# Input load order on the sync queue, and the score path of the two graph-attention layers

A Trainium2 kernel in raw Bass, reviewed for correctness before it was run.

## The reference

~~~python
import numpy as np
import jax
import jax.numpy as jnp
def _softmax(x, axis=-1):
    return jax.nn.softmax(x, axis=axis)
def _gelu(x):
    return jax.nn.gelu(x, approximate=True)
def _silu(x):
    return jax.nn.silu(x)
def _sigmoid(x):
    return jax.nn.sigmoid(x)
def _layernorm(x, axis=-1, eps=1e-05):
    m = jnp.mean(x, axis=axis, keepdims=True)
    v = jnp.var(x, axis=axis, keepdims=True)
    return (x - m) / jnp.sqrt(v + eps)
def _scatter_add(tgt, idx, src, axis=0):
    return tgt.at[idx].add(src)
def _segment_sum(src, seg, n):
    return jax.ops.segment_sum(src, seg, n)
kernel_name = 'mk_adj_resnorm_d4_adj_r2_a56669'
def setup_inputs(seed: int=0):
    np.random.seed(seed)
    _w = jnp.asarray
    def _rec_inputs():
        import jax
        import jax.numpy as jnp
        _gk = jax.random.key(seed)
        x = -0.0005207 + 1.001 * jax.random.normal(jax.random.fold_in(_gk, 1), (16, 512, 128), jnp.float32)
        _a = jax.random.bernoulli(jax.random.fold_in(_gk, 2), 0.015625, (16, 512, 512))
        _a = jnp.logical_or(_a, jnp.swapaxes(_a, -1, -2))
        _a = jnp.logical_or(_a, jnp.eye(512, dtype=bool))
        adj = _a.astype(jnp.int32)
        return (x, adj)
    x, adj = _rec_inputs()
    def _L0_gnn_setup():
        import jax, jax.numpy as jnp
        import numpy as np
        DIM = 128
        HEADS = 8
        HEAD_DIM = DIM // HEADS
        DFF = 4 * DIM
        EPS = 1e-05
        def _layernorm(x, g, b):
            m = jnp.mean(x, axis=-1, keepdims=True)
            v = jnp.mean(jnp.square(x - m), axis=-1, keepdims=True)
            return (x - m) * jax.lax.rsqrt(v + EPS) * g + b
        key = jax.random.key(seed)
        ks = jax.random.split(key, 12)
        B, N = (8, 512)
        s = 1.0 / np.sqrt(DIM)
        x = jax.random.normal(ks[0], (B, N, DIM), dtype=jnp.float32)
        adj = jax.random.randint(ks[1], (B, N, N), 0, 2, dtype=jnp.int32)
        return {'x': x, 'adj': adj, 'Wqkv': jax.random.normal(ks[2], (3 * DIM, DIM), jnp.float32) * s, 'bqkv': jnp.zeros((3 * DIM,), jnp.float32), 'Wo': jax.random.normal(ks[3], (DIM, DIM), jnp.float32) * s, 'bo': jnp.zeros((DIM,), jnp.float32), 'ln1_g': jnp.ones((DIM,), jnp.float32), 'ln1_b': jnp.zeros((DIM,), jnp.float32), 'W1': jax.random.normal(ks[4], (DFF, DIM), jnp.float32) * s, 'b1': jnp.zeros((DFF,), jnp.float32), 'W2': jax.random.normal(ks[5], (DIM, DFF), jnp.float32) * (1.0 / np.sqrt(DFF)), 'b2': jnp.zeros((DIM,), jnp.float32), 'ln2_g': jnp.ones((DIM,), jnp.float32), 'ln2_b': jnp.zeros((DIM,), jnp.float32)}
    _L0_gnn_all = _L0_gnn_setup()
    _L0_gnn_in = {k: v for k, v in _L0_gnn_all.items() if k in ('Wqkv', 'bqkv', 'Wo', 'bo', 'ln1_g', 'ln1_b', 'W1', 'b1', 'W2', 'b2', 'ln2_g', 'ln2_b')}
    del _L0_gnn_all
    def _L1_gnn_setup():
        import jax, jax.numpy as jnp
        import numpy as np
        B, N, D_IN, D_OUT, R = (8, 1024, 128, 128, 4)
        key = jax.random.key(seed)
        k1, k2, k3, k4 = jax.random.split(key, 4)
        x = jax.random.normal(k1, (B, N, D_IN), dtype=jnp.float32)
        adj = jnp.zeros((1,), dtype=jnp.float32)
        relation = jax.random.randint(k2, (B, N, N), 0, R + 1, dtype=jnp.int32)
        weight = jax.random.normal(k3, (R, D_IN, D_OUT), dtype=jnp.float32) * 0.05
        bias = jax.random.normal(k4, (D_OUT,), dtype=jnp.float32) * 0.05
        return {'x': x, 'adj': adj, 'relation': relation, 'weight': weight, 'bias': bias}
    _L1_gnn_all = _L1_gnn_setup()
    _L1_gnn_in = {k: v for k, v in _L1_gnn_all.items() if k in ('adj', 'weight', 'bias')}
    del _L1_gnn_all
    def _L2_gnn_setup():
        import jax, jax.numpy as jnp
        import numpy as np
        NEG_INF = -9000000000000000.0
        ALPHA = 0.2
        key = jax.random.key(seed)
        k1, k2, k3, k4 = jax.random.split(key, 4)
        B, N, Fin, Fout = (8, 1024, 128, 128)
        h = jax.random.normal(k1, (B, N, Fin), dtype=jnp.float32)
        adj = jax.random.randint(k2, (B, N, N), 0, 2, dtype=jnp.int32)
        W = jax.random.normal(k3, (Fin, Fout), dtype=jnp.float32) * 0.05
        a = jax.random.normal(k4, (2 * Fout, 1), dtype=jnp.float32) * 0.05
        return {'h': h, 'adj': adj, 'W': W, 'a': a}
    _L2_gnn_all = _L2_gnn_setup()
    _L2_gnn_in = {k: v for k, v in _L2_gnn_all.items() if k in ('W', 'a')}
    del _L2_gnn_all
    def _L3_gnn_setup():
        import jax, jax.numpy as jnp
        import numpy as np
        B, N, C_IN, H, C_OUT = (8, 512, 128, 4, 128)
        C = C_OUT // H
        ALPHA = 0.2
        NEG_INF = -9000000000000000.0
        key = jax.random.key(seed)
        k1, k2, k3, k4, k5 = jax.random.split(key, 5)
        node_feats = jax.random.normal(k1, (B, N, C_IN), dtype=jnp.float32)
        adj_matrix = jax.random.randint(k2, (B, N, N), 0, 2, dtype=jnp.int32)
        eye = jnp.eye(N, dtype=jnp.int32)[None]
        adj_matrix = jnp.maximum(adj_matrix, eye)
        def xavier(k, shape, fan_in, fan_out, gain=1.414):
            lim = gain * np.sqrt(6.0 / (fan_in + fan_out))
            return jax.random.uniform(k, shape, jnp.float32, -lim, lim)
        W = xavier(k3, (C_OUT, C_IN), C_IN, C_OUT)
        b = jnp.zeros((C_OUT,), dtype=jnp.float32)
        a = xavier(k4, (H, 2 * C), 2 * C, H)
        return {'node_feats': node_feats, 'adj_matrix': adj_matrix, 'W': W, 'b': b, 'a': a}
    _L3_gnn_all = _L3_gnn_setup()
    _L3_gnn_in = {k: v for k, v in _L3_gnn_all.items() if k in ('W', 'b', 'a')}
    del _L3_gnn_all
    return {'x': x, 'adj': adj, 'L0_gnn_Wqkv': _L0_gnn_in['Wqkv'], 'L0_gnn_bqkv': _L0_gnn_in['bqkv'], 'L0_gnn_Wo': _L0_gnn_in['Wo'], 'L0_gnn_bo': _L0_gnn_in['bo'], 'L0_gnn_ln1_g': _L0_gnn_in['ln1_g'], 'L0_gnn_ln1_b': _L0_gnn_in['ln1_b'], 'L0_gnn_W1': _L0_gnn_in['W1'], 'L0_gnn_b1': _L0_gnn_in['b1'], 'L0_gnn_W2': _L0_gnn_in['W2'], 'L0_gnn_b2': _L0_gnn_in['b2'], 'L0_gnn_ln2_g': _L0_gnn_in['ln2_g'], 'L0_gnn_ln2_b': _L0_gnn_in['ln2_b'], 'L1_gnn_adj': _L1_gnn_in['adj'], 'L1_gnn_weight': _L1_gnn_in['weight'], 'L1_gnn_bias': _L1_gnn_in['bias'], 'L2_gnn_W': _L2_gnn_in['W'], 'L2_gnn_a': _L2_gnn_in['a'], 'L3_gnn_W': _L3_gnn_in['W'], 'L3_gnn_b': _L3_gnn_in['b'], 'L3_gnn_a': _L3_gnn_in['a']}
def reference(x, adj, L0_gnn_Wqkv, L0_gnn_bqkv, L0_gnn_Wo, L0_gnn_bo, L0_gnn_ln1_g, L0_gnn_ln1_b, L0_gnn_W1, L0_gnn_b1, L0_gnn_W2, L0_gnn_b2, L0_gnn_ln2_g, L0_gnn_ln2_b, L1_gnn_adj, L1_gnn_weight, L1_gnn_bias, L2_gnn_W, L2_gnn_a, L3_gnn_W, L3_gnn_b, L3_gnn_a):
    import jax
    import jax.numpy as jnp
    def _L0_gnn_ref(x, adj, Wqkv, bqkv, Wo, bo, ln1_g, ln1_b, W1, b1, W2, b2, ln2_g, ln2_b):
        import jax, jax.numpy as jnp
        import numpy as np
        DIM = 128
        HEADS = 8
        HEAD_DIM = DIM // HEADS
        DFF = 4 * DIM
        EPS = 1e-05
        def _layernorm(x, g, b):
            m = jnp.mean(x, axis=-1, keepdims=True)
            v = jnp.mean(jnp.square(x - m), axis=-1, keepdims=True)
            return (x - m) * jax.lax.rsqrt(v + EPS) * g + b
        B, N, _ = x.shape
        eye = jnp.eye(N, dtype=bool)[None]
        allowed = (adj > 0) | (jnp.swapaxes(adj, 1, 2) > 0) | eye
        qkv = x @ Wqkv.T + bqkv
        q, k, v = jnp.split(qkv, 3, axis=-1)
        def heads(t):
            return t.reshape(B, N, HEADS, HEAD_DIM).transpose(0, 2, 1, 3)
        q, k, v = (heads(q), heads(k), heads(v))
        scale = 1.0 / np.sqrt(HEAD_DIM)
        scores = jnp.einsum('bhqd,bhkd->bhqk', q * scale, k)
        scores = jnp.where(allowed[:, None], scores, -jnp.inf)
        attn = jax.nn.softmax(scores, axis=-1)
        ctx = jnp.einsum('bhqk,bhkd->bhqd', attn, v)
        ctx = ctx.transpose(0, 2, 1, 3).reshape(B, N, DIM)
        attn_out = ctx @ Wo.T + bo
        x = _layernorm(x + attn_out, ln1_g, ln1_b)
        ff = jax.nn.relu(x @ W1.T + b1) @ W2.T + b2
        x = _layernorm(x + ff, ln2_g, ln2_b)
        return x
    def _L1_gnn_ref(x, adj, relation, weight, bias):
        import jax, jax.numpy as jnp
        import numpy as np
        B, N, D_IN, D_OUT, R = (8, 1024, 128, 128, 4)
        rel_ids = jnp.arange(1, weight.shape[0] + 1, dtype=relation.dtype)
        masks = (relation[None] == rel_ids[:, None, None, None]).astype(x.dtype)
        h = jnp.einsum('rbnm,bmd->rbnd', masks, x)
        y = jnp.einsum('rbnd,rdo->bno', h, weight)
        return y + bias
    def _L2_gnn_ref(h, adj, W, a):
        import jax, jax.numpy as jnp
        import numpy as np
        NEG_INF = -9000000000000000.0
        ALPHA = 0.2
        Fout = W.shape[1]
        Wh = jnp.matmul(h, W)
        a1 = a[:Fout, 0]
        a2 = a[Fout:, 0]
        s1 = jnp.einsum('bnf,f->bn', Wh, a1)
        s2 = jnp.einsum('bnf,f->bn', Wh, a2)
        e = jax.nn.leaky_relu(s1[:, :, None] + s2[:, None, :], negative_slope=ALPHA)
        attn = jnp.where(adj > 0, e, NEG_INF)
        attn = jax.nn.softmax(attn, axis=2)
        h_prime = jnp.matmul(attn, Wh)
        return h_prime
    def _L3_gnn_ref(node_feats, adj_matrix, W, b, a):
        import jax, jax.numpy as jnp
        import numpy as np
        B, N, C_IN, H, C_OUT = (8, 512, 128, 4, 128)
        C = C_OUT // H
        ALPHA = 0.2
        NEG_INF = -9000000000000000.0
        Bb, Nn, _ = node_feats.shape
        Hh, twoC = a.shape
        Cc = twoC // 2
        h = (node_feats @ W.T + b).reshape(Bb, Nn, Hh, Cc)
        a_src, a_dst = (a[:, :Cc], a[:, Cc:])
        l_src = jnp.einsum('bihc,hc->bih', h, a_src)
        l_dst = jnp.einsum('bjhc,hc->bjh', h, a_dst)
        logits = jax.nn.leaky_relu(l_src[:, :, None, :] + l_dst[:, None, :, :], ALPHA)
        logits = jnp.where(adj_matrix[..., None] == 1, logits, NEG_INF)
        probs = jax.nn.softmax(logits, axis=2)
        out = jnp.einsum('bijh,bjhc->bihc', probs, h)
        return out.reshape(Bb, Nn, Hh * Cc)
    x = _layernorm(x + _L0_gnn_ref(x, adj, L0_gnn_Wqkv, L0_gnn_bqkv, L0_gnn_Wo, L0_gnn_bo, L0_gnn_ln1_g, L0_gnn_ln1_b, L0_gnn_W1, L0_gnn_b1, L0_gnn_W2, L0_gnn_b2, L0_gnn_ln2_g, L0_gnn_ln2_b), axis=-1)
    x = _layernorm(x + _L1_gnn_ref(x, L1_gnn_adj, adj, L1_gnn_weight, L1_gnn_bias), axis=-1)
    x = _layernorm(x + _L2_gnn_ref(x, adj, L2_gnn_W, L2_gnn_a), axis=-1)
    x = _layernorm(x + _L3_gnn_ref(x, adj, L3_gnn_W, L3_gnn_b, L3_gnn_a), axis=-1)
    return x
_drawn_inputs = setup_inputs
def setup_inputs(seed=0):
    import zlib
    import numpy as np
    out = dict(_drawn_inputs(seed))
    spreads = {'L0_gnn_bqkv': (0.0, 0.1),
     'L0_gnn_bo': (0.0, 0.1),
     'L0_gnn_ln1_g': (1.0, 0.2),
     'L0_gnn_ln1_b': (0.0, 0.1),
     'L0_gnn_b1': (0.0, 0.1),
     'L0_gnn_b2': (0.0, 0.1),
     'L0_gnn_ln2_g': (1.0, 0.2),
     'L0_gnn_ln2_b': (0.0, 0.1),
     'L3_gnn_b': (0.0, 0.1)}
    factors = {'L1_gnn_bias': 3.024, 'L2_gnn_a': 3.127}
    for name, (base, spread) in spreads.items():
        noise = np.random.default_rng([zlib.crc32(name.encode()), seed]).standard_normal(out[name].shape)
        drawn = base * np.exp(spread * noise) if base else spread * noise
        out[name] = jnp.asarray(drawn.astype(out[name].dtype))
    for name, factor in factors.items():
        out[name] = (out[name] * factor).astype(out[name].dtype)
    return out
~~~

## The kernel before

This version deadlocked:

~~~text
DeadlockException: Deadlock detected!
simulate(): machine quiescent with 15 timeline(s) still parked — deadlock:
  core 0 I-1059: parked on SemWait { wait: SyncWait { sync_type: semaphore, id: 110, ant_name: Some("work_done"), wait_mode: sem_ge_reg, wait_value: None, wait_reg: Some("Activation_tmp_1056") }, receive_overhead_ns: 8 }
  core 0 I-1061: parked on DeviceAcquire { device: Engine { engine: Activation, component: WAIT_STAGE }, role: OTHER, parts: DeviceParts { mask: 65535, mode: 0 } }
  core 0 I-126: parked on SemWait { wait: SyncWait { sync_type: semaphore, id: 124, ant_name: Some("ln_var"), wait_mode: sem_ge_reg, wait_value: None, wait_reg: Some("Pool_tmp_123") }, receive_overhead_ns: 35 }
  core 0 I-128: parked on DeviceAcquire { device: Engine { engine: Pool, component: WAIT_STAGE }, role: OTHER, parts: DeviceParts { mask: 65535, mode: 0 } }
  core 0 I-1574: parked on SemWait { wait: SyncWait { sync_type: semaphore, id: 107, ant_name: Some("adj_loaded"), wait_mode: sem_ge_reg, wait_value: None, wait_reg: Some("DVE_tmp_1571") }, receive_overhead_ns: 7 }
  core 0 I-1575: parked on DeviceAcquire { device: Engine { engine: DVE, component: WAIT_STAGE }, role: OTHER, parts: DeviceParts { mask: 65535, mode: 0 } }
  core 0 I-1576: parked on DeviceAcquire { device: Engine { engine: DVE, component: WAIT_STAGE }, role: OTHER, parts: DeviceParts { mask: 65535, mode: 0 } }
[cut]
~~~

~~~python
import numpy as np
import concourse.bass as bass
from concourse import mybir
from contextlib import ExitStack
B, N, D = 16, 512, 128
P = 128
C = N // P
H0, DH = 8, 16
G0 = 2
DFF = 512
F = DFF // P
R = 4
H3, DC = 4, 32
EPS = 1e-5
ALPHA = 0.2
NEG_INF = -9000000000000000.0
NEG_L0 = -1.0e30
BIG = 3.0e38
WORK = (["q0", "q1", "k0", "k1", "v", "ctx0", "ctx1", "ctxT", "wo", "x1T"] + [f"up{f}" for f in range(F)]
        + ["down", "y0T"] + [f"yw{c}" for c in range(C)] + ["rel", "relT", "y1T", "wh", "s2", "pv2", "y2T", "h3",
                                                           "s3", "pv3"])
TILES0 = [(0, h, c) for h in range(H0) for c in range(C)]
TILES2 = [(2, 0, c) for c in range(C)]
TILES3 = [(3, h, c) for h in range(H3) for c in range(C)]
TILES = TILES0 + TILES2 + TILES3
SCORES = TILES0 + [(2, 0)] + [(3, h) for h in range(H3)]
LN = 6
def build(nc, x, xT, adj, adjT, wqT, wkT, wvT, bq, bk, bv, woT, bo, w1T, b1, w2T, b2, ln1g, ln1b, ln2g, ln2b,
          rel_w, rel_b, w2g, w2gT, a2g, w3T, w3, b3c, b3r, a3, out):
    f32, bf16, i32 = mybir.dt.float32, mybir.dt.bfloat16, mybir.dt.int32
    ALU, ACT = mybir.AluOpType, mybir.ActivationFunctionType
    with ExitStack() as ctx:
        def sb(name, shape, dt=f32):
            return ctx.enter_context(nc.sbuf_tensor(name, shape, dt))
        def sem(name):
            return ctx.enter_context(nc.semaphore(name))
        def bank(name, shape=(P, 512)):
            return ctx.enter_context(nc.psum_tensor(name, list(shape), f32))
        wq_s, wk_s = sb("wq_s", [P, G0, P]), sb("wk_s", [P, G0, P])
        bq_s, bk_s = sb("bq_s", [P, G0]), sb("bk_s", [P, G0])
        wv_s, bv_s = sb("wv_s", [P, P]), sb("bv_s", [P, P])
        wo_s, bo_s = sb("wo_s", [P, P]), sb("bo_s", [P, P])
        w1_s, b1_s = sb("w1_s", [P, DFF]), sb("b1_s", [P, F])
        w2_s, b2_s = sb("w2_s", [P, F, P]), sb("b2_s", [P, P])
        ln1g_s, ln1b_s = sb("ln1g_s", [P, P]), sb("ln1b_s", [P, P])
        ln2g_s, ln2b_s = sb("ln2g_s", [P, P]), sb("ln2b_s", [P, P])
        relw_s, relb_s = sb("relw_s", [P, R * P]), sb("relb_s", [P, 1])
        w2g_s, w2gT_s, a2_s = sb("w2g_s", [P, P]), sb("w2gT_s", [P, P]), sb("a2_s", [P, 2])
        w3T_s, w3_s = sb("w3T_s", [P, P]), sb("w3_s", [P, P])
        b3c_s, b3r_s, a3_s = sb("b3c_s", [P, 1]), sb("b3r_s", [P, P]), sb("a3_s", [P, 2 * H3])
        LOADS = [(wq_s, wqT), (wk_s, wkT), (bq_s, bq), (bk_s, bk), (wv_s, wvT), (bv_s, bv), (wo_s, woT), (bo_s, bo),
                 (w1_s, w1T), (b1_s, b1), (w2_s, w2T), (b2_s, b2), (ln1g_s, ln1g), (ln1b_s, ln1b), (ln2g_s, ln2g),
                 (ln2b_s, ln2b), (relw_s, rel_w), (relb_s, rel_b), (w2g_s, w2g), (w2gT_s, w2gT), (a2_s, a2g),
                 (w3T_s, w3T), (w3_s, w3), (b3c_s, b3c), (b3r_s, b3r), (a3_s, a3)]
        ident = sb("ident", [P, P])
        offdiag = sb("offdiag", [P, C, 512], bf16)
        half_neg = sb("half_neg", [P, C])
        b3w = sb("b3w", [P, P])
        wa_s = sb("wa_s", [P, 2 + 2 * H3])
        wd_s = sb("wd_s", [P, 1 + H3, P])
        c3 = sb("c3", [P, 2 * H3])
        c3s = sb("c3s", [P, H3])
        xT_s, x_s = sb("xT_s", [P, 512]), sb("x_s", [P, C, P])
        adj_s, adjT_s = sb("adj_s", [P, C, 512], i32), sb("adjT_s", [P, C, 512], i32)
        bias0, bias2, bias3 = (sb(f"bias{k}", [P, C, 512], bf16) for k in (0, 2, 3))
        relT = sb("relT", [P, R, C, 512], bf16)
        qT, kT = sb("qT", [P, G0, 512]), sb("kT", [P, G0, 512])
        V = sb("V", [P, C * H0, 32])
        masked = sb("masked", [P, 2, 512])
        probs = sb("probs", [P, 2, 512])
        probsT_flat = sb("probsT", [P, 2 * 4 * C * 512])
        probsT = probsT_flat.rearrange("p (u h c i) -> p u h c i", u=2, h=4, c=C)
        leaky = sb("leaky", [P, 2, 512])
        low = sb("low", [P, 2, 512])
        negmax, den, rden = (sb(n, [P, len(TILES)]) for n in ("negmax", "den", "rden"))
        ctx_s = sb("ctx_s", [P, G0, 512])
        rden0 = sb("rden0", [P, G0, C, 4])
        ctxn, ctxnT = sb("ctxn", [P, C, H0, DH]), sb("ctxnT", [P, 512])
        t_s, u_s = sb("t_s", [P, C, P]), sb("u_s", [P, C, P])
        stats, mv = sb("stats", [P, C, 6]), sb("mv", [P, C, 2])
        vare, rstd = sb("vare", [P, C]), sb("rstd", [P, C])
        x1, x1T, hT = sb("x1", [P, C, P]), sb("x1T", [P, 512]), sb("hT", [P, F, 512])
        y0T = y1T = y2T = x1T
        x2 = sb("x2", [P, C, P])
        y0 = sb("y0", [P, C, P])
        yrest = sb("yrest", [P, R * P])
        ysplit = probsT_flat[:, C * 512:C * 512 + C * 3 * R * P // 2].bitcast(bf16)\
            .rearrange("p (c s n) -> p c s n", c=C, s=3)
        adjmax = ysplit[:, :, 0, :]
        relo = pv3_s = ctxnT
        y1 = sb("y1", [P, C, P])
        wh = sb("wh", [P, C, P])
        s_c, s_low = sb("s_c", [P, C, 1 + H3]), sb("s_low", [P, C, 1 + H3])
        y2 = sb("y2", [P, C, P])
        h3 = wh
        y3 = sb("y3", [P, C, P])
        scores = [bank(f"scores_ps{k}") for k in range(2)]
        tr = [bank(f"tr_ps{k}") for k in range(2)]
        acc = bank("acc_ps")
        work = [bank(f"work_ps{k}") for k in range(3)]
        weights_loaded = sem("weights_loaded")
        pool_const, dve_const, prep_ps, prep_sb = (sem(n) for n in ("pool_const", "dve_const", "prep_ps", "prep_sb"))
        xT_loaded, x_loaded, adj_loaded = sem("xT_loaded"), sem("x_loaded"), sem("adj_loaded")
        masks_ready, x_used = sem("masks_ready"), sem("x_used")
        work_done = sem("work_done")
        work_out = [sem(f"work_out{k}") for k in range(3)]
        scores_done = sem("scores_done")
        low_done = sem("low_done")
        masked_done = sem("masked_done")
        exp_done = sem("exp_done")
        turned = sem("turned")
        probsT_act, probsT_dve = sem("probsT_act"), sem("probsT_dve")
        acc_done, acc_out = sem("acc_done"), sem("acc_out")
        ctxn_ready = sem("ctxn_ready")
        ln_var, ln_rstd, ln_out = sem("ln_var"), sem("ln_rstd"), sem("ln_out")
        yhi, ymid, ylo = sem("yhi"), sem("ymid"), sem("ylo")
        stored = sem("stored")
        dve_chain = sem("dve_chain")
        NT, NW = len(TILES), len(WORK)
        def uses(b, name):
            n = WORK.index(name)
            return work_out[n % 3], b * len(range(n % 3, NW, 3)) + n // 3
        def out_of(b, name):
            s, n = uses(b, name)
            return s, n + 1
        def before(b, total, n, slots=2):
            return b * total + max(n - slots + 1, 0)
        block = ctx.enter_context(nc.Block())
        def flat(t):
            return t.rearrange("p c d -> p (c d)")
        def chunks(t):
            return t.rearrange("p (c d) -> p c d", c=C)
        def each_chunk(row):
            return row[:].unsqueeze(1).broadcast_to([P, C, P])
        @block.sync
        def _(sp):
            for dst, src in LOADS:
                sp.dma_start(dst[:], src).then_inc(weights_loaded, 16)
            with sp.Fori(0, B) as b:
                sp.wait_ge(*uses(b, "v"))
                sp.dma_start(xT_s[:], xT[b]).then_inc(xT_loaded, 16)
                sp.wait_ge(masks_ready, b)
                sp.dma_start(adj_s[:], adj[b].rearrange("(c p) j -> p c j", p=P)).then_inc(adj_loaded, 16)
                sp.dma_start(adjT_s[:], adjT[b].rearrange("(c p) j -> p c j", p=P)).then_inc(adj_loaded, 16)
                sp.wait_ge(x_used, b)
                sp.dma_start(x_s[:], x[b].rearrange("(c p) d -> p c d", p=P)).then_inc(x_loaded, 16)
            sp.wait_ge(stored, B * 16)
        @block.gpsimd
        def _(pool):
            nc.gpsimd.memset(ident[:], 0.0).then_inc(pool_const, 1)
            nc.gpsimd.memset(offdiag[:], NEG_L0).then_inc(pool_const, 1)
            nc.gpsimd.memset(half_neg[:], -0.5).then_inc(pool_const, 1)
            pool.wait_ge(pool_const, 3)
            nc.gpsimd.affine_select(out=ident[:], in_=ident[:], compare_op=ALU.not_equal, fill=1.0, base=0,
                                    pattern=[[-1, P]], channel_multiplier=1).then_inc(pool_const, 1)
            nc.gpsimd.affine_select(out=offdiag[:], in_=offdiag[:], compare_op=ALU.not_equal, fill=0.0, base=0,
                                    pattern=[[P, C], [-1, 512]], channel_multiplier=1).then_inc(pool_const, 1)
            pool.wait_ge(pool_const, 5)
            with pool.Fori(0, B) as b:
                for n in range(LN):
                    pool.wait_ge(ln_var, b * LN + n + 1)
                    nc.gpsimd.tensor_tensor(rstd[:], vare[:], half_neg[:], ALU.pow).then_inc(ln_rstd, 1)
                pool.wait_ge(ln_out, b * LN + LN)
                pool.dma_start(out[b].rearrange("(c p) d -> p c d", p=P), y3[:]).then_inc(stored, 16)
        @block.tensor
        def _(pe):
            pe.wait_ge(weights_loaded, 16 * len(LOADS))
            pe.wait_ge(dve_const, 2)
            pe.wait_ge(pool_const, 5)
            nc.tensor.matmul(work[0][:, 0:2], w2gT_s[:], a2_s[:], start=True, stop=True)
            nc.tensor.matmul(work[0][:, 2:2 + 2 * H3], w3_s[:], a3_s[:], start=True, stop=True)
            nc.tensor.matmul(work[0][:, 16:16 + 2 * H3], b3w[:], a3_s[:], start=True, stop=True).then_inc(prep_ps, 1)
            pe.wait_ge(prep_sb, 1)
            with pe.Fori(0, B) as b:
                def begin(name):
                    pe.wait_ge(*uses(b, name))
                    return work[WORK.index(name) % 3]
                def transposes(name, src):
                    w = begin(name)
                    for c in range(C):
                        ins = nc.tensor.transpose(w[:, c * P:(c + 1) * P], src(c), ident[:])
                    ins.then_inc(work_done, 1)
                def project(name, xt, w_s):
                    w = begin(name)
                    for c in range(C):
                        ins = nc.tensor.matmul(w[:, c * P:(c + 1) * P], xt[:, c * P:(c + 1) * P], w_s,
                                               start=True, stop=True)
                    ins.then_inc(work_done, 1)
                def turn(t):
                    pe.wait_ge(exp_done, b * NT + t + 1)
                    pe.wait_ge((probsT_act, probsT_dve)[t % 2], b * (NT // 2) + t // 2)
                    for c in range(C):
                        ins = nc.tensor.transpose(tr[t % 2][:, c * P:(c + 1) * P],
                                                  probs[:, t % 2, c * P:(c + 1) * P], ident[:])
                    ins.then_inc(turned, 1)
                def probsT_full(tiles):
                    pe.wait_ge(probsT_act, b * (NT // 2) + tiles // 2)
                    pe.wait_ge(probsT_dve, b * (NT // 2) + tiles // 2)
                def pv(n, buf, tiles, value):
                    probsT_full(tiles)
                    pe.wait_ge(acc_out, b * 3 + n)
                    for c in range(C):
                        for h in range(4):
                            ins = nc.tensor.matmul(acc[32 * h:32 * h + 32, :], value(c, h), probsT[:, buf, h, c, :],
                                                   start=(c == 0), stop=(c == C - 1), tile_position=(0, 32 * h))
                    ins.then_inc(acc_done, 1)
                pe.wait_ge(xT_loaded, b * 16 + 16)
                for name, w_s, g in (("q0", wq_s, 0), ("q1", wq_s, 1), ("k0", wk_s, 0), ("k1", wk_s, 1)):
                    w = begin(name)
                    nc.tensor.matmul(w[:], w_s[:, g, :], xT_s[:], start=True, stop=True).then_inc(work_done, 1)
                project("v", xT_s, wv_s[:])
                for name in ("q0", "q1", "k0", "k1", "v"):
                    pe.wait_ge(*out_of(b, name))
                n0 = len(TILES0)
                for t in range(n0 + 1):
                    if t < n0:
                        _l, h, c = TILES0[t]
                        g, r = h // 4, 32 * (h % 4)
                        pe.wait_ge(masked_done, before(b, NT, t))
                        nc.tensor.matmul(scores[t % 2][:], qT[r:r + 32, g, c * P:(c + 1) * P], kT[r:r + 32, g, :],
                                         start=True, stop=True).then_inc(scores_done, 1)
                    if t >= 1:
                        turn(t - 1)
                    if t == n0 // 2 + 2:
                        pv(0, 0, n0 // 2, lambda c, h: V[:, c * H0 + h, :])
                pv(1, 1, n0, lambda c, h: V[:, c * H0 + 4 + h, :])
                for g in range(G0):
                    pe.wait_ge(acc_out, b * 3 + g + 1)
                    transposes(f"ctx{g}", lambda c: ctx_s[:, g, c * P:(c + 1) * P])
                pe.wait_ge(*out_of(b, "ctx0"))
                pe.wait_ge(*out_of(b, "ctx1"))
                transposes("ctxT", lambda c: ctxn[:, c, :, :].rearrange("p h d -> p (h d)"))
                pe.wait_ge(*out_of(b, "ctxT"))
                project("wo", ctxnT, wo_s[:])
                pe.wait_ge(ln_out, b * LN + 1)
                transposes("x1T", lambda c: x1[:, c, :])
                pe.wait_ge(*out_of(b, "x1T"))
                for f in range(F):
                    w = begin(f"up{f}")
                    nc.tensor.matmul(w[:], w1_s[:, f * P:(f + 1) * P], x1T[:], start=True, stop=True)\
                        .then_inc(work_done, 1)
                for f in range(F):
                    pe.wait_ge(*out_of(b, f"up{f}"))
                w = begin("down")
                for c in range(C):
                    for f in range(F):
                        ins = nc.tensor.matmul(w[:, c * P:(c + 1) * P], hT[:, f, c * P:(c + 1) * P], w2_s[:, f, :],
                                               start=(f == 0), stop=(f == F - 1))
                ins.then_inc(work_done, 1)
                pe.wait_ge(ln_out, b * LN + 3)
                transposes("y0T", lambda c: y0[:, c, :])
                pe.wait_ge(*out_of(b, "y0T"))
                for c in range(C):
                    w = begin(f"yw{c}")
                    nc.tensor.matmul(w[:], y0T[:, c * P:(c + 1) * P], relw_s[:], start=True, stop=True)\
                        .then_inc(work_done, 1)
                w = begin("rel")
                pe.wait_ge(masks_ready, b + 1)
                for c in range(C):
                    pe.wait_ge(ylo, b * C + c + 1)
                    for part in range(3):
                        for r in range(R):
                            ins = nc.tensor.matmul(w[:], ysplit[:, c, part, r * P:(r + 1) * P], relT[:, r, c, :],
                                                   start=(c == part == r == 0),
                                                   stop=(c == C - 1 and part == 2 and r == R - 1))
                ins.then_inc(work_done, 1)
                pe.wait_ge(*out_of(b, "rel"))
                transposes("relT", lambda c: relo[:, c * P:(c + 1) * P])
                def attend(first, tiles, xt, s_name, wh_name, w_s, s_cols):
                    project(wh_name, xt, w_s)
                    w = begin(s_name)
                    k = s_cols.stop - s_cols.start
                    for c in range(C):
                        ins = nc.tensor.matmul(w[:, c * k:c * k + k], xt[:, c * P:(c + 1) * P], wa_s[:, s_cols],
                                               start=True, stop=True)
                    ins.then_inc(work_done, 1)
                    for t in range(len(tiles) + 1):
                        if t < len(tiles) and t % C == 0:
                            layer, h, _c = tiles[t]
                            n = SCORES.index((layer, h))
                            pe.wait_ge(masked_done, b * NT + max(first + t - C, n0))
                            nc.tensor.matmul(scores[n % 2][:], wd_s[:, n - n0, :], xt[:], start=True,
                                             stop=True).then_inc(scores_done, 1)
                        if t >= 1:
                            turn(first + t - 1)
                pe.wait_ge(ln_out, b * LN + 4)
                transposes("y1T", lambda c: y1[:, c, :])
                pe.wait_ge(*out_of(b, "y1T"))
                attend(n0, TILES2, y1T, "s2", "wh", w2g_s[:], slice(0, 1))
                pe.wait_ge(*out_of(b, "wh"))
                w = begin("pv2")
                probsT_full(n0 + C)
                for c in range(C):
                    for cj in range(C):
                        ins = nc.tensor.matmul(w[:, c * P:(c + 1) * P], probsT[:, 0, 0, cj, c * P:(c + 1) * P],
                                               wh[:, cj, :], start=(cj == 0), stop=(cj == C - 1))
                ins.then_inc(work_done, 1)
                pe.wait_ge(ln_out, b * LN + 5)
                transposes("y2T", lambda c: y2[:, c, :])
                pe.wait_ge(*out_of(b, "y2T"))
                attend(n0 + C, TILES3, y2T, "s3", "h3", w3T_s[:], slice(2, 2 + H3))
                pe.wait_ge(*out_of(b, "h3"))
                pv(2, 1, NT, lambda c, h: h3[:, c, h * DC:(h + 1) * DC])
                pe.wait_ge(acc_out, b * 3 + 3)
                transposes("pv3", lambda c: pv3_s[:, c * P:(c + 1) * P])
        @block.scalar
        def _(act):
            act.wait_ge(weights_loaded, 16 * len(LOADS))
            with act.Fori(0, B) as b:
                def take(name):
                    n = WORK.index(name)
                    act.wait_ge(work_done, b * NW + n + 1)
                    return work[n % 3], work_out[n % 3]
                def copy(name, dst):
                    w, read = take(name)
                    nc.scalar.activation(dst, w[:], ACT.Copy).then_inc(read, 1)
                def exps(t):
                    act.wait_ge(masked_done, b * NT + t + 1)
                    act.wait_ge(turned, before(b, NT, t))
                    nc.scalar.activation(probs[:, t % 2, :], masked[:, t % 2, :], ACT.Exp, bias=negmax[:, t:t + 1],
                                         scale=-1.0, accum_out=den[:, t:t + 1]).then_inc(exp_done, 1)
                def evacuate(t, buf):
                    act.wait_ge(turned, b * NT + t + 1)
                    _l, h, c = TILES[t]
                    nc.scalar.activation(probsT[:, buf, h % 4, :, c * P:(c + 1) * P],
                                         tr[t % 2].rearrange("p (c i) -> p c i", c=C), ACT.Copy)\
                        .then_inc(probsT_act, 1)
                def sums(n, dst):
                    act.wait_ge(acc_done, b * 3 + n + 1)
                    nc.scalar.activation(dst, acc[:], ACT.Copy).then_inc(acc_out, 1)
                for g in range(G0):
                    w, read = take(f"k{g}")
                    nc.scalar.activation(kT[:, g, :], w[:], ACT.Identity, bias=bk_s[:, g:g + 1]).then_inc(read, 1)
                n0 = len(TILES0)
                for t in range(n0 + 1):
                    if t < n0:
                        exps(t)
                    if t >= 1 and (t - 1) % 2 == 0:
                        evacuate(t - 1, (t - 1) // 16)
                    if t == n0 // 2 + 4:
                        sums(0, ctx_s[:, 0, :])
                sums(1, ctx_s[:, 1, :])
                copy("ctxT", ctxnT[:])
                copy("x1T", x1T[:])
                for f in range(F):
                    w, read = take(f"up{f}")
                    nc.scalar.activation(hT[:, f, :], w[:], ACT.Relu, bias=b1_s[:, f:f + 1]).then_inc(read, 1)
                copy("y0T", y0T[:])
                for c in range(C):
                    act.wait_ge(work_done, b * NW + WORK.index(f"yw{c}") + 1)
                    nc.scalar.activation(ysplit[:, c, 0, :], work[WORK.index(f"yw{c}") % 3][:], ACT.Copy)\
                        .then_inc(yhi, 1)
                    act.wait_ge(*out_of(b, f"yw{c}"))
                    nc.scalar.activation(ysplit[:, c, 1, :], yrest[:], ACT.Copy).then_inc(ymid, 1)
                w, read = take("rel")
                nc.scalar.activation(relo[:], w[:], ACT.Identity, bias=relb_s[:]).then_inc(read, 1)
                def attend(first, tiles, k0, buf):
                    def lows(t):
                        layer, h, c = tiles[t]
                        act.wait_ge(scores_done, b * len(SCORES) + SCORES.index((layer, h)) + 1)
                        act.wait_ge(masked_done, b * NT + first + max(t - 1, 0))
                        nc.scalar.activation(low[:, t % 2, :], scores[SCORES.index((layer, h)) % 2][:], ACT.Identity,
                                             bias=s_low[:, c, k0 + h:k0 + h + 1], scale=ALPHA).then_inc(low_done, 1)
                    lows(0)
                    for t in range(len(tiles) + 1):
                        if t + 1 < len(tiles):
                            lows(t + 1)
                        if t < len(tiles):
                            exps(first + t)
                        if t >= 1 and (t - 1) % 2 == 0:
                            evacuate(first + t - 1, buf)
                copy("y1T", y1T[:])
                copy("wh", wh[:])
                act.wait_ge(*out_of(b, "s2"))
                attend(n0, TILES2, 0, 0)
                copy("y2T", y2T[:])
                act.wait_ge(*out_of(b, "s3"))
                attend(n0 + C, TILES3, 1, 1)
                sums(2, pv3_s[:])
        @block.vector
        def _(dve):
            nc.vector.memset(V[:], 1.0).then_inc(dve_const, 1)
            dve.wait_ge(weights_loaded, 16 * len(LOADS))
            nc.vector.tensor_copy(b3w[:], b3c_s[:].broadcast_to([P, P])).then_inc(dve_const, 1)
            dve.wait_ge(prep_ps, 1)
            nc.vector.tensor_copy(wa_s[:], work[0][:, 0:2 + 2 * H3]).then_inc(dve_const, 1)
            nc.vector.tensor_copy(c3[:], work[0][:, 16:16 + 2 * H3]).then_inc(dve_const, 1)
            dve.wait_ge(dve_const, 4)
            nc.vector.tensor_copy(wd_s[:, 0, :], wa_s[:, 1:2].broadcast_to([P, P])).then_inc(dve_const, 1)
            for h in range(H3):
                k = 2 + H3 + h
                nc.vector.tensor_copy(wd_s[:, 1 + h, :], wa_s[:, k:k + 1].broadcast_to([P, P])).then_inc(dve_const, 1)
            nc.vector.tensor_tensor(c3s[:], c3[:, 0:H3], c3[:, H3:2 * H3], ALU.add).then_inc(prep_sb, 1)
            dve.wait_ge(prep_sb, 1)
            dve.wait_ge(pool_const, 5)
            with dve.Fori(0, B) as b:
                nc.vector.sem_clear(dve_chain)
                chain = [0]
                def link(ins):
                    chain[0] += 1
                    ins.then_inc(dve_chain, 1)
                def linked():
                    dve.wait_ge(dve_chain, chain[0])
                def take(name):
                    n = WORK.index(name)
                    dve.wait_ge(work_done, b * NW + n + 1)
                    return work[n % 3], work_out[n % 3]
                def layernorm(n, src, dst, gain=None, shift=None):
                    linked()
                    for c in range(C):
                        link(nc.vector.bn_stats(stats[:, c, :], src[:, c, :]))
                    linked()
                    for c in range(C):
                        link(nc.vector.bn_aggr(mv[:, c, :], stats[:, c, :]))
                    linked()
                    nc.vector.tensor_scalar(vare[:], mv[:, :, 1], EPS, None, ALU.add).then_inc(ln_var, 1)
                    dve.wait_ge(ln_rstd, b * LN + n + 1)
                    if gain is None:
                        for c in range(C):
                            ins = nc.vector.tensor_scalar(dst[:, c, :], src[:, c, :], mv[:, c, 0:1], rstd[:, c:c + 1],
                                                          ALU.subtract, ALU.mult)
                            if c < C - 1:
                                link(ins)
                        ins.then_inc(ln_out, 1)
                    else:
                        for c in range(C):
                            link(nc.vector.tensor_scalar(dst[:, c, :], src[:, c, :], mv[:, c, 0:1], rstd[:, c:c + 1],
                                                         ALU.subtract, ALU.mult))
                        linked()
                        link(nc.vector.tensor_tensor(dst[:], dst[:], each_chunk(gain), ALU.mult))
                        linked()
                        nc.vector.tensor_tensor(dst[:], dst[:], each_chunk(shift), ALU.add).then_inc(ln_out, 1)
                dve.wait_ge(adj_loaded, b * 32 + 32)
                link(nc.vector.tensor_tensor(adjmax, adj_s[:], adjT_s[:], ALU.max))
                link(nc.vector.tensor_scalar(bias2[:], adj_s[:], 0.0, NEG_INF, ALU.is_le, ALU.mult))
                link(nc.vector.tensor_scalar(bias3[:], adj_s[:], 1.0, NEG_INF, ALU.not_equal, ALU.mult))
                for r in range(R):
                    ins = nc.vector.tensor_scalar(relT[:, r, :, :], adjT_s[:], float(r + 1), None, ALU.is_equal)
                    if r < R - 1:
                        link(ins)
                ins.then_inc(masks_ready, 1)
                linked()
                link(nc.vector.scalar_tensor_tensor(bias0[:], adjmax, 0.0, offdiag[:], ALU.is_le, ALU.mult))
                for g in range(G0):
                    w, read = take(f"q{g}")
                    nc.vector.tensor_scalar(qT[:, g, :], w[:], bq_s[:, g:g + 1], float(DH) ** -0.5, ALU.add, ALU.mult)\
                        .then_inc(read, 1)
                w, read = take("v")
                nc.vector.tensor_tensor(V.rearrange("p (c h) k -> p c h k", c=C)[:, :, :, 0:DH],
                                        w.rearrange("p (c h d) -> p c h d", c=C, h=H0),
                                        bv_s.rearrange("p (h d) -> p h d", h=H0).unsqueeze(1)
                                        .broadcast_to([P, C, H0, DH]), ALU.add).then_inc(read, 1)
                linked()
                def mask(t, src, bias):
                    nc.vector.tensor_tensor_reduce(out=masked[:, t % 2, :], in0=src, in1=bias, scale=-1.0, scalar=BIG,
                                                   op0=ALU.add, op1=ALU.min, accum_out=negmax[:, t:t + 1])\
                        .then_inc(masked_done, 1)
                def evacuate(t, buf):
                    dve.wait_ge(turned, b * NT + t + 1)
                    _l, h, c = TILES[t]
                    nc.vector.tensor_copy(probsT[:, buf, h % 4, :, c * P:(c + 1) * P],
                                          tr[t % 2].rearrange("p (c i) -> p c i", c=C)).then_inc(probsT_dve, 1)
                n0 = len(TILES0)
                for t in range(n0 + 2):
                    if t < n0:
                        dve.wait_ge(scores_done, b * len(SCORES) + t + 1)
                        dve.wait_ge(exp_done, before(b, NT, t))
                        mask(t, scores[t % 2][:], bias0[:, TILES0[t][2], :])
                    if t >= 2 and (t - 2) % 2 == 1:
                        evacuate(t - 2, (t - 2) // 16)
                for g in range(G0):
                    w, read = take(f"ctx{g}")
                    w4 = w.rearrange("p (c h k) -> p c h k", c=C, h=4)
                    link(nc.vector.reciprocal(rden0[:, g, :, :], w4[:, :, :, DH]))
                    linked()
                    nc.vector.tensor_tensor(ctxn[:, :, 4 * g:4 * g + 4, :], w4[:, :, :, 0:DH],
                                            rden0[:, g, :, :].unsqueeze(3).broadcast_to([P, C, 4, DH]), ALU.mult)\
                        .then_inc(read, 1)
                w, read = take("wo")
                dve.wait_ge(x_loaded, b * 16 + 16)
                nc.vector.tensor_tensor(flat(t_s), w[:], flat(x_s), ALU.add).then_inc(read, 1)
                dve.wait_ge(*out_of(b, "wo"))
                link(nc.vector.tensor_tensor(u_s[:], t_s[:], each_chunk(bo_s), ALU.add))
                layernorm(0, u_s, x1, ln1g_s, ln1b_s)
                dve.wait_ge(ln_out, b * LN + 1)
                w, read = take("down")
                nc.vector.tensor_tensor(flat(t_s), w[:], flat(x1), ALU.add).then_inc(read, 1)
                dve.wait_ge(*out_of(b, "down"))
                link(nc.vector.tensor_tensor(u_s[:], t_s[:], each_chunk(b2_s), ALU.add))
                layernorm(1, u_s, x2, ln2g_s, ln2b_s)
                dve.wait_ge(ln_out, b * LN + 2)
                nc.vector.tensor_tensor(flat(t_s), flat(x_s), flat(x2), ALU.add).then_inc(x_used, 1)
                dve.wait_ge(x_used, b + 1)
                layernorm(2, t_s, y0)
                for c in range(C):
                    w, read = take(f"yw{c}")
                    dve.wait_ge(yhi, b * C + c + 1)
                    dve.wait_ge(ylo, b * C + c)
                    nc.vector.tensor_tensor(yrest[:], w[:], ysplit[:, c, 0, :], ALU.subtract).then_inc(read, 1)
                    dve.wait_ge(*out_of(b, f"yw{c}"))
                    dve.wait_ge(ymid, b * C + c + 1)
                    nc.vector.tensor_tensor(ysplit[:, c, 2, :], yrest[:], ysplit[:, c, 1, :], ALU.subtract)\
                        .then_inc(ylo, 1)
                w, read = take("relT")
                dve.wait_ge(ln_out, b * LN + 3)
                nc.vector.tensor_tensor(flat(t_s), w[:], flat(y0), ALU.add).then_inc(read, 1)
                dve.wait_ge(*out_of(b, "relT"))
                layernorm(3, t_s, y1)
                def attend(first, tiles, k0, bias, buf):
                    for t in range(len(tiles) + 2):
                        if t < len(tiles):
                            _l, h, c = tiles[t]
                            dve.wait_ge(low_done, b * len(TILES2 + TILES3) + first - n0 + t + 1)
                            dve.wait_ge(exp_done, b * NT + first + max(t - 1, 0))
                            link(nc.vector.scalar_tensor_tensor(
                                leaky[:, t % 2, :], scores[SCORES.index(tiles[t][:2]) % 2][:],
                                s_c[:, c, k0 + h:k0 + h + 1], low[:, t % 2, :], ALU.add, ALU.max))
                            linked()
                            mask(first + t, leaky[:, t % 2, :], bias[:, c, :])
                        if t >= 2 and (t - 2) % 2 == 1:
                            evacuate(first + t - 2, buf)
                w, read = take("s2")
                link(nc.vector.tensor_copy(s_c[:, :, 0], w[:, 0:C]))
                linked()
                nc.vector.tensor_scalar(s_low[:, :, 0], w[:, 0:C], ALPHA, None, ALU.mult).then_inc(read, 1)
                attend(n0, TILES2, 0, bias2, 0)
                dve.wait_ge(exp_done, b * NT + n0 + C)
                link(nc.vector.reciprocal(rden[:, 0:C], den[:, n0:n0 + C]))
                linked()
                w, read = take("pv2")
                dve.wait_ge(ln_out, b * LN + 4)
                for c in range(C):
                    ins = nc.vector.scalar_tensor_tensor(t_s[:, c, :], w[:, c * P:(c + 1) * P], rden[:, c:c + 1],
                                                         y1[:, c, :], ALU.mult, ALU.add)
                    if c < C - 1:
                        link(ins)
                ins.then_inc(read, 1)
                dve.wait_ge(*out_of(b, "pv2"))
                layernorm(4, t_s, y2)
                w, read = take("h3")
                nc.vector.tensor_tensor(h3[:], chunks(w), each_chunk(b3r_s), ALU.add).then_inc(read, 1)
                w, read = take("s3")
                link(nc.vector.tensor_tensor(s_c[:, :, 1:1 + H3], w[:, 0:C * H3].rearrange("p (c h) -> p c h", h=H3),
                                             c3s[:].unsqueeze(1).broadcast_to([P, C, H3]), ALU.add))
                linked()
                nc.vector.tensor_scalar(s_low[:, :, 1:1 + H3], s_c[:, :, 1:1 + H3], ALPHA, None, ALU.mult)\
                    .then_inc(read, 1)
                attend(n0 + C, TILES3, 1, bias3, 1)
                dve.wait_ge(exp_done, b * NT + NT)
                link(nc.vector.reciprocal(rden[:, C:C + C * H3], den[:, n0 + C:NT]))
                linked()
                w, read = take("pv3")
                nc.vector.tensor_tensor(u_s.rearrange("p c (h k) -> p c h k", h=H3),
                                        w.rearrange("p (c h k) -> p c h k", c=C, h=H3),
                                        rden[:, C:C + C * H3].rearrange("p (h c) -> p c h", h=H3)
                                        .unsqueeze(3).broadcast_to([P, C, H3, DC]), ALU.mult).then_inc(read, 1)
                dve.wait_ge(*out_of(b, "pv3"))
                dve.wait_ge(ln_out, b * LN + 5)
                link(nc.vector.tensor_tensor(flat(t_s), flat(u_s), flat(y2), ALU.add))
                dve.wait_ge(stored, b * 16)
                layernorm(5, t_s, y3)
                dve.wait_ge(ln_out, b * LN + LN)
                linked()
def heads_padded(w):
    rows = w.reshape(G0, 4, DH, -1)
    padded = np.zeros((G0, 4, 32, rows.shape[-1]), w.dtype)
    padded[:, :, :DH] = rows
    return padded.reshape(G0, P, -1)
def kernel(**inputs):
    import concourse.bacc as bacc
    from concourse.bass_utils import run_bass_kernel_spmd
    v = {k: np.asarray(a) for k, a in inputs.items()}
    wqkv, bqkv = v["L0_gnn_Wqkv"], v["L0_gnn_bqkv"]
    def rows(a):
        return np.broadcast_to(a, (P, a.size))
    a3 = v["L3_gnn_a"]
    a3_blocks = np.zeros((P, 2 * H3), a3.dtype)
    for h in range(H3):
        a3_blocks[h * DC:(h + 1) * DC, h] = a3[h, :DC]
        a3_blocks[h * DC:(h + 1) * DC, H3 + h] = a3[h, DC:]
    arrays = {
        "x": v["x"], "xT": v["x"].transpose(0, 2, 1), "adj": v["adj"], "adjT": v["adj"].transpose(0, 2, 1),
        "wqT": heads_padded(wqkv[:D]).transpose(2, 0, 1), "wkT": heads_padded(wqkv[D:2 * D]).transpose(2, 0, 1),
        "wvT": wqkv[2 * D:].T, "bq": heads_padded(bqkv[:D, None])[:, :, 0].T,
        "bk": heads_padded(bqkv[D:2 * D, None])[:, :, 0].T, "bv": rows(bqkv[2 * D:]),
        "woT": v["L0_gnn_Wo"].T, "bo": rows(v["L0_gnn_bo"]), "w1T": v["L0_gnn_W1"].T,
        "b1": v["L0_gnn_b1"].reshape(F, P).T, "w2T": v["L0_gnn_W2"].T.reshape(F, P, D).transpose(1, 0, 2),
        "b2": rows(v["L0_gnn_b2"]), "ln1g": rows(v["L0_gnn_ln1_g"]), "ln1b": rows(v["L0_gnn_ln1_b"]),
        "ln2g": rows(v["L0_gnn_ln2_g"]), "ln2b": rows(v["L0_gnn_ln2_b"]),
        "rel_w": v["L1_gnn_weight"].transpose(1, 0, 2).reshape(D, R * D), "rel_b": v["L1_gnn_bias"][:, None],
        "w2g": v["L2_gnn_W"], "w2gT": v["L2_gnn_W"].T, "a2g": v["L2_gnn_a"].reshape(2, D).T,
        "w3T": v["L3_gnn_W"].T, "w3": v["L3_gnn_W"], "b3c": v["L3_gnn_b"][:, None], "b3r": rows(v["L3_gnn_b"]),
        "a3": a3_blocks,
    }
    nc = bacc.Bacc("TRN2", target_bir_lowering=False, num_devices=1)
    data, args = {}, []
    for name, a in arrays.items():
        data[f"{name}_in"] = np.ascontiguousarray(a)
        args.append(nc.dram_tensor(f"{name}_in", a.shape, mybir.dt.from_np(a.dtype), kind="ExternalInput").ap())
    args.append(nc.dram_tensor("out", v["x"].shape, mybir.dt.float32, kind="ExternalOutput").ap())
    build(nc, *args)
    return run_bass_kernel_spmd(nc, [data], core_ids=[0]).results[0]["out"]
~~~

## The change

The load of `xT_s` moves behind the `x_used` wait, so the first trip needs no PSUM work before it and later trips overwrite `xT_s` only after layer 0 has consumed it. In the two graph-attention layers ScalarE now copies each score row once from PSUM into a double-buffered SBUF tile `targets`. Both ScalarE (`low`) and VectorE (`leaky`) read that tile, so only one engine reads a score bank. Each `mask` now waits on the VectorE chain and issues a tiny memset that takes the waits ahead of `tensor_tensor_reduce`.

~~~diff
--- before.py
+++ after.py
@@ -70,13 +70,15 @@
         probs = sb("probs", [P, 2, 512])
         probsT_flat = sb("probsT", [P, 2 * 4 * C * 512])
         probsT = probsT_flat.rearrange("p (u h c i) -> p u h c i", u=2, h=4, c=C)
         leaky = sb("leaky", [P, 2, 512])
+        targets = sb("targets", [P, 2, 512])
         low = sb("low", [P, 2, 512])
         negmax, den, rden = (sb(n, [P, len(TILES)]) for n in ("negmax", "den", "rden"))
         ctx_s = sb("ctx_s", [P, G0, 512])
         rden0 = sb("rden0", [P, G0, C, 4])
         ctxn, ctxnT = sb("ctxn", [P, C, H0, DH]), sb("ctxnT", [P, 512])
+        waited = sb("waited", [P, 1])
         t_s, u_s = sb("t_s", [P, C, P]), sb("u_s", [P, C, P])
         stats, mv = sb("stats", [P, C, 6]), sb("mv", [P, C, 2])
         vare, rstd = sb("vare", [P, C]), sb("rstd", [P, C])
         x1, x1T, hT = sb("x1", [P, C, P]), sb("x1T", [P, 512]), sb("hT", [P, F, 512])
@@ -104,8 +106,9 @@
         masks_ready, x_used = sem("masks_ready"), sem("x_used")
         work_done = sem("work_done")
         work_out = [sem(f"work_out{k}") for k in range(3)]
         scores_done = sem("scores_done")
+        d_copied = sem("d_copied")
         low_done = sem("low_done")
         masked_done = sem("masked_done")
         exp_done = sem("exp_done")
         turned = sem("turned")
@@ -136,14 +139,13 @@
         def _(sp):
             for dst, src in LOADS:
                 sp.dma_start(dst[:], src).then_inc(weights_loaded, 16)
             with sp.Fori(0, B) as b:
-                sp.wait_ge(*uses(b, "v"))
-                sp.dma_start(xT_s[:], xT[b]).then_inc(xT_loaded, 16)
                 sp.wait_ge(masks_ready, b)
                 sp.dma_start(adj_s[:], adj[b].rearrange("(c p) j -> p c j", p=P)).then_inc(adj_loaded, 16)
                 sp.dma_start(adjT_s[:], adjT[b].rearrange("(c p) j -> p c j", p=P)).then_inc(adj_loaded, 16)
                 sp.wait_ge(x_used, b)
+                sp.dma_start(xT_s[:], xT[b]).then_inc(xT_loaded, 16)
                 sp.dma_start(x_s[:], x[b].rearrange("(c p) d -> p c d", p=P)).then_inc(x_loaded, 16)
             sp.wait_ge(stored, B * 16)
         @block.gpsimd
         def _(pool):
@@ -277,9 +279,10 @@
                     for t in range(len(tiles) + 1):
                         if t < len(tiles) and t % C == 0:
                             layer, h, _c = tiles[t]
                             n = SCORES.index((layer, h))
-                            pe.wait_ge(masked_done, b * NT + max(first + t - C, n0))
+                            pe.wait_ge(masked_done, b * NT + n0)
+                            pe.wait_ge(d_copied, b * (1 + H3) + max(n - n0 - 1, 0))
                             nc.tensor.matmul(scores[n % 2][:], wd_s[:, n - n0, :], xt[:], start=True,
                                              stop=True).then_inc(scores_done, 1)
                         if t >= 1:
                             turn(first + t - 1)
@@ -356,11 +359,16 @@
                 nc.scalar.activation(relo[:], w[:], ACT.Identity, bias=relb_s[:]).then_inc(read, 1)
                 def attend(first, tiles, k0, buf):
                     def lows(t):
                         layer, h, c = tiles[t]
-                        act.wait_ge(scores_done, b * len(SCORES) + SCORES.index((layer, h)) + 1)
+                        n = SCORES.index((layer, h)) - n0
+                        if c == 0:
+                            act.wait_ge(scores_done, b * len(SCORES) + n0 + n + 1)
+                            act.wait_ge(masked_done, b * NT + n0 + C * max(n - 1, 0))
+                            nc.scalar.activation(targets[:, n % 2, :], scores[n % 2][:], ACT.Copy).then_inc(d_copied, 1)
+                            act.wait_ge(d_copied, b * (1 + H3) + n + 1)
                         act.wait_ge(masked_done, b * NT + first + max(t - 1, 0))
-                        nc.scalar.activation(low[:, t % 2, :], scores[SCORES.index((layer, h)) % 2][:], ACT.Identity,
+                        nc.scalar.activation(low[:, t % 2, :], targets[:, n % 2, :], ACT.Identity,
                                              bias=s_low[:, c, k0 + h:k0 + h + 1], scale=ALPHA).then_inc(low_done, 1)
                     lows(0)
                     for t in range(len(tiles) + 1):
                         if t + 1 < len(tiles):
@@ -451,8 +459,10 @@
                                         bv_s.rearrange("p (h d) -> p h d", h=H0).unsqueeze(1)
                                         .broadcast_to([P, C, H0, DH]), ALU.add).then_inc(read, 1)
                 linked()
                 def mask(t, src, bias):
+                    linked()
+                    link(nc.vector.memset(waited[:], 0.0))
                     nc.vector.tensor_tensor_reduce(out=masked[:, t % 2, :], in0=src, in1=bias, scale=-1.0, scalar=BIG,
                                                    op0=ALU.add, op1=ALU.min, accum_out=negmax[:, t:t + 1])\
                         .then_inc(masked_done, 1)
                 def evacuate(t, buf):
@@ -512,11 +522,10 @@
                             _l, h, c = tiles[t]
                             dve.wait_ge(low_done, b * len(TILES2 + TILES3) + first - n0 + t + 1)
                             dve.wait_ge(exp_done, b * NT + first + max(t - 1, 0))
                             link(nc.vector.scalar_tensor_tensor(
-                                leaky[:, t % 2, :], scores[SCORES.index(tiles[t][:2]) % 2][:],
+                                leaky[:, t % 2, :], targets[:, SCORES.index(tiles[t][:2]) % 2, :],
                                 s_c[:, c, k0 + h:k0 + h + 1], low[:, t % 2, :], ALU.add, ALU.max))
-                            linked()
                             mask(first + t, leaky[:, t % 2, :], bias[:, c, :])
                         if t >= 2 and (t - 2) % 2 == 1:
                             evacuate(first + t - 2, buf)
                 w, read = take("s2")
~~~

## The check

The check is the build for the chip, then a run in the instruction-level simulator with its race detector on. The run must end, and the outputs must be finite and agree with the reference within bounds. The ways it can end:

A. it passes
B. a data race: two accesses to the same memory (SBUF, PSUM or DRAM) that nothing orders, a PSUM bank conflict among them
C. a semaphore race: a wait that different increments can meet, or an increment or clear that is not ordered with a wait and can change what the wait sees
D. deadlock or hang: instructions wait on each other for ever, whether the build finds the cycle, the simulator stops, or the run times out
E. NaN or inf turns up in an output or on the way
F. wrong values: finite, but they differ from the reference by more than the check allows
G. a read of memory that was never written or still holds another tile's data, or an access out of bounds
H. the build refuses the kernel: no space, an operand or instruction that the hardware rules do not allow, or a check of the builder such as low-precision accumulation
I. the chip stops the program with an error

## The review, before the run

**The earlier stop.** `sp.wait_ge(*uses(b, "v"))` asked for `work_out[1] >= 1` in trip 0. That count comes from reading q1, which needs `xT_s`. SP now waits `masks_ready >= b`, loads adj, waits `x_used >= b`, then loads xT and x. All these values are 0 in trip 0. In trip b+1, `x_used >= b+1` comes after VectorE took "v" through `work_done`, so all PE reads of `xT_s` are finished.

**Score banks.** SCORES has 37 entries; the attention rows are n=32..36.
- PE waits `masked_done >= b*52+32` and `d_copied >= b*5 + max(n-33,0)`.
- n=34 needs copy 1 (n=32), n=35 needs 2, n=36 needs 3. Each is the previous user of the same bank.
- In the next trip, t=0 waits `masked_done >= (b+1)*52`. That follows `low_done`, which follows every copy.
- VectorE no longer reads these banks in `attend`, so there is no ScalarE/VectorE overlap on them.

**`targets`.** With relative n, the copy waits `masked_done >= b*52 + 32 + 4*max(n-1,0)`. For n=2 that is 36 (all tiles of n=0), for n=3 it is 40, for n=4 it is 44. ScalarE waits on its own `d_copied` before reading. VectorE reads after `low_done`. n0=32 is even, so relative and absolute parity agree.

**`low`, `leaky`, `masked`, `probs`.** Tile t reuses the slot of t-2. The waits on `masked_done`, `exp_done` and `turned` count to t-1 in each case. The leaky-to-mask dependency is kept by the `linked()` now inside `mask`.

**`waited` and `dve_chain`.** Every memset is linked and the next `linked()` waits for it. The trip ends in `linked()` before `sem_clear`, and only VectorE waits on this semaphore.

**Work banks.** The 30 names are emitted in WORK order, ten per bank. Each has one `work_done` and one `work_out` increment. For the yw banks, VectorE reads only after `yhi`, so two engines never read one bank together.

**`tr` and `acc`.** Even tiles go to ScalarE and odd tiles to VectorE, 26 each per trip. `acc` is used three times per trip, with matching `acc_done` and `acc_out`. Its four interleaved groups sit in different quadrants, which the Trainium skill's "PSUM — Partial Sum Buffer" page treats as separate zero regions.

**Aliases.**
- `ysplit` covers floats 2048..5119 of `probsT`. Layer 2 uses 0..2047 and layer 3 uses buffer 1. `adjmax` is read by the bias0 op before tile 4 can be evacuated there.
- `h3 = wh` is rewritten after `take("pv2")`.
- `ctxnT`/`relo`/`pv3_s` and the x1T aliases are ordered by PE order and `work_done`.

**Deadlock.** At ScalarE loop step t=3 of layer 3, `lows(4)` needs score n=34. PE issues it after `turn(first+2)`, which needs an exp from ScalarE step 2 and an evacuation from step 1. There is no cycle. The same check works for `pv(0)` at t=18 and `sums(0)` at t=20.

**Space.** The tensors sum to 210,668 bytes per partition, including the new 4,100. The usable size is about 212,992 ("SBUF — State Buffer"). It fits with about 2.3 KB left before padding.

**Numerics.** `masked` is -(s+bias), and its minimum is -max. Exp with scale -1 then gives exp(s-max). Every row has its diagonal allowed, so denominators are positive. leaky = max(s, 0.2s) is preserved by the new source. The bf16 three-way split keeps layer 1 precise. All PSUM columns that are read have been written.

**Least trust.** The place is `mask`. It relies on `tensor_tensor_reduce` scaling the sum rather than one operand, and on an in-order start behind the memset that carries the wait. The earlier run stopped in trip 0 before reaching it. The similar reliance on in-order VectorE completion at `masks_ready` comes next.

Chances: A 62%, B 10%, C 4%, D 5%, E 3%, F 7%, G 2%, H 5%, I 2%.

Forecast: A

## The result

The version passed the check.

## Why

**The load order on SP decides the difference between the two runs.** In the earlier code SP stood first at `sp.wait_ge(*uses(b, "v"))` and only then issued the `xT_s` load and both adj loads. "v" has index 4, so this asks for `work_out[1] >= b*10 + 1`.

In trip 0 only the read of q1 (index 1, same bank) can give that count. PE stood at `pe.wait_ge(xT_loaded, b * 16 + 16)` before q0 and q1. SP therefore waited for VectorE's read of q1, which waited for PE, which waited for SP. VectorE was also short of `adj_loaded`, as the printed list shows. SP's own line is not among the printed lines, so its part is read from the code.

Now SP waits for `masks_ready >= b` and `x_used >= b`, both 0 in trip 0. In later trips `x_used` comes after VectorE has taken "v" through `work_done`, so PE has finished with `xT_s`. Asking `x_used` for b + 1 would have closed a loop again (not run).

**The score path.** Before, `low` on ScalarE and `leaky` on VectorE both read the score bank. `lows(t+1)` waited only for tile t-1 to be masked, so nothing ordered it against `leaky(t)` on the same bank. "PSUM — Partial Sum Buffer" in the Trainium skill counts two engines reading one bank and quadrant together as a collision. The earlier run stopped before this point, so that the old path would fail is not run.

Now ScalarE alone reads the bank, into `targets[:, n % 2, :]`:
- `masked_done >= b*52 + 32 + 4*max(n-1, 0)` covers all four tiles of row n-2, the last user of that half.
- `act.wait_ge(d_copied, b * (1 + H3) + n + 1)` orders ScalarE's read behind its own write. Leaving it out would leave that read with no wait on the copy (not run).
- VectorE follows through `low_done`. It picks the half by the absolute index and ScalarE by the relative one. They agree because n0 = 32 is even; with an odd n0 the two choices would differ (not run).
- PE's new `d_copied` wait asks for 0, 0, 1, 2 and 3 copies, which is right. It is also covered twice: `turn` already makes PE wait for exps that ScalarE issues after those copies.

**`low` and `leaky`.** `lows(t+1)` waits until tile t-1 is masked, and that mask follows `leaky(t-1)`. The `linked()` that left `attend` now opens `mask`, so `leaky` is still written before it is read. Removing it without the one in `mask` would have left `tensor_tensor_reduce` reading an unordered write (not run).

**`dve_chain`.** Each memset of `waited` is linked, and each trip ends in `linked()` before the next `nc.vector.sem_clear(dve_chain)`.

**Values and space.** The pass shows that in the simulator `tensor_tensor_reduce` with `scale=-1.0` and `ALU.min` gives negated scores and row shifts that serve as used, and that the new tiles fit. It does not prove the shift to be the exact negated maximum, since another finite shift per row would cancel in the softmax.

**Not settled.** No run leaves out a single part of the change. The evidence does not say whether the memset in `mask` or the `targets` copy was needed to pass. It shows only that the code with all of them passes.

## On a chip

The pass does not show that Vector instructions on a chip finish in the order the counts suppose. `masks_ready` is raised only by the last `relT` op, while SP then reloads `adj_s`, which earlier Vector ops read. This rests on the code; no run on a chip is shown.

## The review in hindsight

The forecast was right. The step that decided it was working the old SP wait out with numbers: `work_out[1] >= 1` in trip 0 can only come from q1, which needs `xT_s`. The review then showed that both remaining SP waits are 0 in trip 0 and that `x_used` protects `xT_s` later. The counts for `d_copied` and `masked_done` row by row closed the second new area.

Two gaps are real but did no harm. It treated the `d_copied` wait on PE as what protects the score banks, and did not see that `turn` already orders them. It also said VectorE no longer reads the banks without showing that the old `lows(t+1)` and `leaky(t)` were unordered, which is the reason such a copy matters.

Its doubt about whether `tensor_tensor_reduce` scales the sum was fair. Nothing in the code settles it, and the pass now does for the simulator.

## What to carry to other kernels

When a load inside a loop gets a "buffer is free" wait, put trip 0 into it: the count must be reachable without the data that the load brings. When two engines read one PSUM bank, look for a wait that orders those reads; if one engine copies the bank to SBUF instead, check that the copy's readers wait for the copy, that its double buffer waits for the last reader, and that the bank's next writer waits for the copy. When a wait moves from a call site into a helper, check that every caller still has it before the read.
